# A change to a kernel

A Trainium2 kernel in raw Bass. Each change is traced through the code before it is run; then its result is given, and at the end why.

## The inputs

From the reference program:

~~~python
kernel_name = 'mk_lm_tower_d1_tok_ids512_r4_9d927a'
~~~

The reference program's inputs, by name, type and shape:

~~~text
x: int32 [2, 2048]
L0_tok_weight: float32 [64, 128]
L0_tok_end_ids: int32 [2]
L0_attn_Wq: float32 [8, 16]
L0_attn_Wk: float32 [8, 16]
L0_attn_Wv: float32 [8, 16, 16]
L0_attn_Wm: float32 [128, 128]
L0_ffn_ln_g: float32 [128]
L0_ffn_ln_b: float32 [128]
L0_ffn_w_r: float32 [8, 128]
L0_ffn_b_r: float32 [8]
L0_ffn_W1: float32 [8, 128, 512]
L0_ffn_b1: float32 [8, 512]
L0_ffn_W2: float32 [8, 512, 128]
L0_ffn_b2: float32 [8, 128]
~~~

## The kernel

This version passes the check below. Parts that the changes do not touch are left out, as marked.

~~~python
from contextlib import ExitStack
import numpy as np
import concourse.bass as bass
from concourse import mybir
F32 = mybir.dt.float32
F32R = mybir.dt.float32r
BF16 = mybir.dt.bfloat16
I32 = mybir.dt.int32
ALU = mybir.AluOpType
ACT = mybir.ActivationFunctionType
AX = mybir.AxisListType
P = 128
B, T, D = 2, 2048, 128
SYM = 64
STATES = 3
CLS = STATES * SYM
ROWS = B * CLS
NT = ROWS // P
H, HD = 8, 16
HA = HD + 1
VB = 2 * HA
LOW = 32
KR = LOW + B * H
Q_HI, Q_LO = 2 * LOW, 3 * LOW
E, DH = 8, 512
FT = DH // P
J = T // P
EPS = 1e-5
HALF = 64
PAIRS = H // 2
ABSENT = 1e18
BANK = 512
UNITS = NT * PAIRS
GR = LOW + E
HT = 2 * B
def build(nc, x, weight, end_ids, columns, wv, wm, b_r, w1, ffn_columns, w2, out):
    ctx = ExitStack()
    with ctx:
        def sb(name, shape, dt=F32):
            return ctx.enter_context(nc.sbuf_tensor(name, shape, dt))
        def sem(name):
            return ctx.enter_context(nc.semaphore(name))
        ps = ctx.enter_context(nc.psum_tensor("ps", [P, 8, BANK], F32))
# ... lines 44 to 59 left out
        ident = sb("ident", [P, P])
# ... lines 61 to 64 left out
        iota_part = sb("iota_part", [P, 1])
# ... lines 66 to 72 left out
        before = sb("before", [P, E, E])
        neg_half = sb("neg_half", [P, NT])
        warm = sb("warm", [P, 1])
        warm2 = sb("warm2", [P, 1])
# ... lines 77 to 95 left out
        cls_dram = nc.dram_tensor("cls_dram", [1, B * J * P], BF16).ap()
# ... lines 97 to 106 left out
        h0 = sb("h0", [P, NT, D])
        u_h0 = sb("u_h0", [P, NT, D])
        kq_cols = sb("kq_cols", [P, 4, LOW])
        keys_hl = sb("keys_hl", [P, STATES, SYM], F32R)
        key_side = sb("key_side", [P, STATES, H, SYM], F32R)
        query_side = sb("query_side", [P, ROWS], F32R)
        count = sb("count", [P, B * STATES])
        v_rows = sb("v_rows", [P, STATES * D])
        count_half = sb("count_half", [P, B * STATES, 2])
        v_cnt = sb("v_cnt", [P, STATES, PAIRS, P])
        base_scale = sb("base_scale", [P, NT])
        base_shift = sb("base_shift", [P, NT])
        prob = sb("prob", [P, PAIRS, STATES, ROWS])
        prob_flat = prob[:].rearrange("p k s q -> p (k s q)")
        iota_sym = (prob_flat[:, 0:SYM * B * J // 2].bitcast(BF16)
                    .rearrange("p (c t) -> p c t", c=SYM))
        hot_sym = (prob_flat[:, SYM * B * J // 2:SYM * B * J].bitcast(BF16)
                   .rearrange("p (c t) -> p c t", c=SYM))
        closest = sb("closest", [P, NT, H])
# ... lines 126 to 130 left out
        h1 = sb("h1", [P, NT, D])
        stats3 = sb("stats3", [P, NT, 6])
        mv3 = sb("mv3", [P, NT, 2])
        var3 = sb("var3", [P, NT, 2])
        rstd3 = sb("rstd3", [P, NT, 2])
        hn = sb("hn", [P, NT, D])
        hn_t = sb("hn_t", [P, ROWS])
        hn_hi = sb("hn_hi", [P, ROWS], F32R)
        hn_lo = sb("hn_lo", [P, ROWS], F32R)
        logit = sb("logit", [P, NT, E])
        above = sb("above", [P, NT, E, E])
        tie = xn[:].rearrange("p k d -> p (k d)")[:, 0:NT * E * E].rearrange("p (t o e) -> p t o e", t=NT, o=E)
        rank = sb("rank", [P, NT, E])
        top = sb("top", [P, NT, 1])
        shifted = sb("shifted", [P, NT, E])
        e_exp = sb("e_exp", [P, NT, E])
        chosen = sb("chosen", [P, NT, E])
        gsum = sb("gsum", [P, NT, 1])
        grec = sb("grec", [P, NT, 1])
        gate = sb("gate", [P, NT, P])
        gates_hl = sb("gates_hl", [P, ROWS], F32R)
        term = sb("term", [P, 2, ROWS])
        acc = sb("acc", [P, ROWS])
        gate_bc = sb("gate_bc", [P, 2, ROWS])
        tab = sb("tab", [P, NT, 2, D], F32R)
        w1_flat = w1_f[:].rearrange("p e f -> p (e f)")
        hid = w1_flat[:, 0:2 * FT * ROWS].rearrange("p (k t r) -> p k t r", k=2, t=FT)
        base = w1_flat[:, 2 * FT * ROWS:2 * FT * ROWS + ROWS].rearrange("p (t d) -> p t d", t=NT)
# ... lines 159 to 186 left out
        xnt_ready = sem("xnt_ready")
        twice_ready = sem("twice_ready")
        kq_zero = sem("kq_zero")
        kq_ready = sem("kq_ready")
        row_masks = sem("row_masks")
        query_zero = sem("query_zero")
        batch_rows = sem("batch_rows")
        queryrow_done = sem("queryrow_done")
        query_split = sem("query_split")
        value_zero = sem("value_zero")
        xb_ready = sem("xb_ready")
        moments_done = sem("moments_done")
        side_ready = sem("side_ready")
        last_side = sem("last_side")
        direct_done = sem("direct_done")
        closest_ready = sem("closest_ready")
        turned_done = sem("turned_done")
        square_ready = sem("square_ready")
        near_ready = sem("near_ready")
# ... lines 206 to 225 left out
        o_done = sem("o_done")
        base_coef = sem("base_coef")
        u_ready = sem("u_ready")
        headst_done = sem("headst_done")
        headst_ready = sem("headst_ready")
        heads_ready = sem("heads_ready")
        att_done = sem("att_done")
        att_read = sem("att_read")
        h1_ready = sem("h1_ready")
        base_ready = sem("base_ready")
        baset_done = sem("baset_done")
        baset_ready = sem("baset_ready")
        hn_ready = sem("hn_ready")
        hnt_done = sem("hnt_done")
        hnt_ready = sem("hnt_ready")
        hn_split = sem("hn_split")
        logit_done = sem("logit_done")
        logit_read = sem("logit_read")
        shifted_ready = sem("shifted_ready")
        gexp_ready = sem("gexp_ready")
        gate_zero = sem("gate_zero")
        gate_ready = sem("gate_ready")
        gatet_done = sem("gatet_done")
        gate_split = sem("gate_split")
        w1_hi_ready = sem("w1_hi_ready")
        w1_lo_ready = sem("w1_lo_ready")
        up_done = sem("up_done")
        gelu_ready = sem("gelu_ready")
        down_done = sem("down_done")
# ... lines 255 to 270 left out
        BK_QUERY, BK_KEY = 4, 3
        DIRECT_BANKS = (0, 1)
        TURNED_BANKS = (2, 4, 5)
        NEAR_BANKS = (3, 2, 1)
        O_BANKS = (7, 6)
        CHAIN_BANKS = (3, 0, 3)
        ROUTE_BANKS = (4, 5, 4)
        TILE_COLS = (slice(0, P), slice(P, 2 * P), slice(HALF, HALF + P))
        HOT_RUN = J // 2
        HOT_STEPS = HT * J // HOT_RUN
        Y_GROUPS = B * J // 2
        OUTPUTS = [(0, 1), (1, 1)] + [(g, 2) for g in range(2, Y_GROUPS - 2, 2)] + [(Y_GROUPS - 2, 1), (Y_GROUPS - 1, 1)]
        SMALL = 3
        def heads_parts(i):
            return (1, 3, 4)[i]
        def tile(i):
            return slice(i * P, (i + 1) * P)
        def att_bank(i):
            return CHAIN_BANKS[i]
        def direct_bank(n):
            return ps[:, DIRECT_BANKS[n % 2], 0:CLS * 2]
        def turned_bank(n):
            return ps[:, TURNED_BANKS[n % 3], 0:ROWS]
# ... lines 294 to 317 left out
        def _(pool):
            n = 0
            def step(ins):
                nonlocal n
                n += 1
                ins.then_inc(pool_step, 1)
            def settle():
                pool.wait_ge(pool_step, n)
            G = nc.gpsimd
# ... lines 327 to 372 left out
            G.memset(keys_hl[Q_LO:Q_LO + H].bitcast(F32), -1.0).then_inc(key_zero, 1)
            pool.wait_ge(key_zero, 2)
            G.memset(gate[:], 0.0).then_inc(gate_zero, 1)
            pool.wait_ge(var_ready, 1)
            G.tensor_tensor(rstd[:, 1, 0:2], var[:, 1, 0:2], neg_half[:, 0:2], ALU.pow).then_inc(rstd_ready, 1)
            def low_w1(e):
                pool.wait_ge(w1_hi_ready, e + 1)
                G.tensor_tensor(w1_lo[:, e], w1_f[:, e], w1_hi[:, e].bitcast(F32), ALU.subtract).then_inc(w1_lo_ready, 1)
            def roots(i):
                for k in (1, 0):
                    pool.wait_ge(var3_ready, 2 * i + 2 - k)
                    G.tensor_tensor(rstd3[:, i, k:k + 1], var3[:, i, k:k + 1], neg_half[:, 0:1],
                                    ALU.pow).then_inc(rstd3_ready, 1)
            pool.wait_ge(var_ready, 2)
            G.tensor_tensor(rstd[:, 0], var[:, 0], neg_half[:], ALU.pow).then_inc(rstd_ready, 1)
            def weigh_counts():
                pool.wait_ge(values_copied, 2)
                pool.wait_ge(row_masks, 2)
                step(G.tensor_tensor(count_half[:], count[:].unsqueeze(2)
                                     .to_broadcast([P, B * STATES, 2]), half_of_row[:].unsqueeze(1)
                                     .to_broadcast([P, B * STATES, 2]), ALU.mult))
                settle()
                pool.wait_ge(value_zero, 1)
                for b in range(B):
                    G.tensor_copy(v_cnt[:, :, :, b * VB:(b + 1) * VB].rearrange("p s k (m e) -> p s k m e", m=2)[..., HD],
                                  count_half[:, b * STATES:(b + 1) * STATES].unsqueeze(2)
                                  .to_broadcast([P, STATES, PAIRS, 2])).then_inc(v_ready, 1)
            def weigh_values(b):
                heads_of = [P, PAIRS, 2, HD]
                for st in range(STATES):
                    G.tensor_tensor(v_cnt[:, st, :, b * VB:(b + 1) * VB].rearrange("p k (m e) -> p k m e", m=2)[..., 0:HD],
                                    v_rows[:, st * D:(st + 1) * D].rearrange("p (k m e) -> p k m e", k=PAIRS, m=2),
                                    count_half[:, b * STATES + st].unsqueeze(1).unsqueeze(3).to_broadcast(heads_of),
                                    ALU.mult).then_inc(v_ready, 1)
            weigh_counts()
            weigh_values(0)
            weigh_values(1)
            pool.wait_ge(side_ready, PAIRS - 1)
            pool.wait_ge(last_side, 2)
            for e in range(E):
                low_w1(e)
            for i in range(NT):
                roots(i)
            def sum_up(e):
                pool.wait_ge(term_ready, e + 1)
                if e == 0:
                    pool.wait_ge(baset_ready, 1)
                else:
                    pool.wait_ge(acc_ready, e)
                G.tensor_tensor(acc[:], acc[:], term[:, e % 2], ALU.add).then_inc(acc_ready, 1)
            for e in range(E - 2):
                sum_up(e)
        @block.scalar
        def _(act):
            act.dma_start(ends_i[:], end_ids.to_broadcast([P, 2])).then_inc(end_in, 16)
            act.dma_start(cols[:], columns).then_inc(cols_in, 16)
            for dst, src in ((wm_sb[:], wm), (br_row[:], b_r.to_broadcast([P, E])), (ffn_cols[:], ffn_columns)):
                act.dma_start(dst, src).then_inc(small_in, 16)
            act.wait_ge(ident_ready, 2)
            nc.scalar.activation(warm[:], iota_part[:], ACT.Exp, scale=-1.0)
            act.wait_ge(query_zero, 1)
            act.wait_ge(row_masks, 1)
            nc.scalar.activation(query_side[0:KR].rearrange("p (b q) -> p b q", b=B),
                                 batch_of_row[0:KR].unsqueeze(2).to_broadcast([KR, B, CLS]), ACT.Copy).then_inc(batch_rows, 1)
            act.wait_ge(xf_ready, 1)
            nc.scalar.activation(x_b[:], x_f[:].rearrange("p b j -> p (b j)"), ACT.Copy).then_inc(xb_ready, 1)
            nc.scalar.activation(v_cnt[:, :, :, B * VB:P].rearrange("p s k n -> p (s k) n"),
                                 ident[:, 0:P - B * VB].unsqueeze(1).to_broadcast([P, STATES * PAIRS, P - B * VB]),
                                 ACT.Copy, scale=0.0).then_inc(value_zero, 1)
            for n, (a, z) in enumerate(((0, 2), (2, 3))):
                act.wait_ge(h0_done, n + 1)
                nc.scalar.activation(h0[:, a:z], ps[:, BK_H0, a * D:z * D].rearrange("p (t d) -> p t d", d=D),
                                     ACT.Copy).then_inc(h0_ready, 1)
            def high_w1(e):
                act.wait_ge(w1_in[e // 2], 16)
                nc.scalar.activation(w1_hi[:, e], w1_f[:, e], ACT.Copy).then_inc(w1_hi_ready, 1)
            def squares(n):
                k, st = n // STATES, n % STATES
                act.wait_ge(turned_done, n + 1)
                nc.scalar.activation(prob[:, k, st], turned_bank(n), ACT.Square, scale=0.5).then_inc(square_ready, 1)
            def spread_near(i):
                act.wait_ge(closest_ready, PAIRS * (i + 1))
                nc.scalar.activation(near[:, i], closest[:, i].unsqueeze(2).to_broadcast([P, H, SYM]), ACT.Square,
                                     scale=0.5).then_inc(near_ready, 1)
            def exps(i, k):
                act.wait_ge(shift_ready, i * PAIRS + k + 1)
                p = prob[:, k, :, tile(i)]
                nc.scalar.activation(p, p, ACT.Exp, scale=-1.0).then_inc(prob_ready, 1)
            def turn_heads(i):
                act.wait_ge(headst_done, i + 1)
                nc.scalar.activation(heads_t[:, i], ps[:, att_bank(i), 2 * P:3 * P], ACT.Copy).then_inc(headst_ready, 1)
            def take_residual(i):
                act.wait_ge(att_done, i + 1)
                nc.scalar.activation(h1[:, i], ps[:, att_bank(i), 3 * P:4 * P], ACT.Copy).then_inc(h1_ready, 1)
            def take_rows(i):
                act.wait_ge(hnt_done, i + 1)
                nc.scalar.activation(hn_t[:, tile(i)], ps[:, ROUTE_BANKS[i], 0:P], ACT.Identity, scale=g_col,
                                     bias=b_col).then_inc(hnt_ready, 1)
            for e in range(E):
                high_w1(e)
            def residual_base(i):
                if i == 0:
                    act.wait_ge(base_coef, 1)
                nc.scalar.activation(u_h0[:, i], h0[:, i], ACT.Identity, scale=base_scale[:, i:i + 1],
                                     bias=base_shift[:, i:i + 1]).then_inc(u_ready, 1)
            for i in range(NT):
                residual_base(i)
            act.wait_ge(clsrow_done, 1)
            nc.scalar.activation(cls_row[:], ps[0:B * J, BK_CNT, 384:512], ACT.Copy).then_inc(clsrow_ready, 1)
            act.wait_ge(keyrow_done, 1)
            nc.scalar.activation(query_side[Q_HI:Q_LO + H].rearrange("p (b q) -> p b q", b=B),
                                 ps[Q_HI:Q_LO + H, BK_KEY, 0:CLS].unsqueeze(1).to_broadcast([Q_LO + H - Q_HI, B, CLS]),
                                 ACT.Copy).then_inc(query_split, 1)
            def spread_keys(h):
                act.wait_ge(key_split, 2)
                nc.scalar.activation(key_side[:, :, h], keys_hl[:].bitcast(F32), ACT.Copy,
                                     scale=head_of_row[:, h:h + 1]).then_inc(last_side, 1)
            spread_keys(H - 2)
            spread_keys(H - 1)
# ... lines 492 to 494 left out
            act.wait_ge(count_done, 1)
            nc.scalar.activation(count[:], ps[:, BK_CNT, 256:256 + B * STATES], ACT.Copy).then_inc(values_copied, 1)
            act.wait_ge(v_done, 1)
            nc.scalar.activation(v_rows[:], ps[:, BK_QV, 0:STATES * D], ACT.Copy).then_inc(values_copied, 1)
            for n in range(2, 5):
                squares(n)
# ... lines 501 to 507 left out
            exps(0, 3)
            spread_near(2)
            for k in range(PAIRS):
                exps(1, k)
            exps(2, 0)
            exps(2, 1)
            turn_heads(0)
            exps(2, 2)
            exps(2, 3)
            take_residual(0)
            turn_heads(1)
            take_rows(0)
            take_residual(1)
            turn_heads(2)
            take_rows(1)
            take_residual(2)
            take_rows(2)
            act.wait_ge(shifted_ready, 1)
            nc.scalar.activation(e_exp[:], shifted[:], ACT.Exp).then_inc(gexp_ready, 1)
            nc.scalar.activation(warm2[:], iota_part[:], ACT.Gelu)
            act.wait_ge(small_in, 16 * SMALL)
            def take_gates(e):
                act.wait_ge(gateb_done, e + 1)
                if e >= 2:
                    act.wait_ge(term_ready, e - 1)
                nc.scalar.activation(gate_bc[:, e % 2], ps[:, 6, 0:ROWS], ACT.Copy).then_inc(gateb_ready, 1)
            for e in range(E):
                for f in range(FT):
                    n = e * FT + f
                    act.wait_ge(up_done, n + 1)
                    if e >= 2:
                        act.wait_ge(down_done, n - 2 * FT + 1)
                    nc.scalar.activation(hid[:, e % 2, f], ps[:, n % 4, 0:ROWS], ACT.Gelu,
                                         bias=b1_col[:, e, f:f + 1]).then_inc(gelu_ready, 1)
                    if e == 2 and f == 0:
                        act.wait_ge(baset_done, 1)
                        nc.scalar.activation(acc[:], ps[:, 6, 0:ROWS], ACT.Copy).then_inc(baset_ready, 1)
                    if e >= 2 and f == (2 if e == 2 else 1):
                        take_gates(e - 2)
            take_gates(E - 2)
            take_gates(E - 1)
            for g in range(Y_GROUPS):
                act.wait_ge(y_done, g + 1)
                nc.scalar.activation(y[:, g * 2 // J, g * 2 % J:g * 2 % J + 2],
                                     ps[:, (g + NT) % 8, :].rearrange("p (j k d) -> p j k d", j=2, k=2)[:, :, 0],
                                     ACT.Copy).then_inc(y_hi, 1)
        @block.vector
        def _(dve):
            n = 0
            def step(ins):
                nonlocal n
                n += 1
                ins.then_inc(dve_step, 1)
            def settle():
                dve.wait_ge(dve_step, n)
            V = nc.vector
# ... lines 564 to 570 left out
            V.tensor_reduce(batch_of_row[:], ident[:].rearrange("p (j b h) -> p b j h", b=B, h=H), AX.XY,
                            ALU.add).then_inc(row_masks, 1)
            settle()
            for s, k in ((1, 1), (2, 0)):
# ... lines 575 to 580 left out
            V.tensor_tensor(gather[:], ident[0:SYM, 0:SYM].unsqueeze(1).to_broadcast(blocks),
                            end_hot[:].unsqueeze(2).to_broadcast(blocks), ALU.add).then_inc(gather_ready, 1)
            dve.wait_ge(xf_ready, 1)
            step(V.tensor_scalar(code0[:], x_f[:], ends_f[:, 0:1], 2.0, ALU.is_equal, ALU.mult))
# ... lines 585 to 590 left out
            for b in range(B):
                V.tensor_tensor_scan(local[:, b, ::-1], no_end[:, b, ::-1], code[:, b, ::-1], 0.0,
                                     ALU.mult, ALU.add).then_inc(total_ready, 1)
            def hot_symbols(b):
                half = slice(b * J, (b + 1) * J)
                V.tensor_tensor(hot_sym[:, :, half], x_b[:, half].unsqueeze(1).to_broadcast([P, SYM, J]),
                                iota_sym[:, :, half], ALU.is_equal).then_inc(hot_ready, 1)
            dve.wait_ge(xb_ready, 1)
            hot_symbols(0)
            dve.wait_ge(total_done, 1)
            step(V.tensor_copy(total_row[:], ps[0:B, BK_CNT, 0:P]))
            settle()
            step(V.tensor_scalar(total_none[:], total_row[:], 0.0, None, ALU.is_equal))
            settle()
            V.tensor_tensor_scan(carry_row[:, 0:P][:, ::-1], total_none[:, ::-1], total_row[:, ::-1], 0.0,
                                 ALU.mult, ALU.add).then_inc(carry_ready, 1)
            def moments(src, i, st, m):
                step(V.bn_stats(st[:, i], src))
                settle()
                step(V.bn_aggr(m[:, i], st[:, i]))
                settle()
            dve.wait_ge(h0_ready, 1)
            for i in range(2):
                V.bn_stats(stats[:, i], h0[:, i]).then_inc(moments_done, 1)
            dve.wait_ge(carry_done, 1)
            step(V.tensor_copy(carry[:], ps[:, BK_XNT, 2 * P:2 * P + B]))
            settle()
            for b in range(B):
                step(V.tensor_tensor_scan(final[:, b, ::-1], no_end[:, b, ::-1], code[:, b, ::-1],
                                          carry[:, b:b + 1], ALU.mult, ALU.add))
# ... lines 621 to 625 left out
            settle()
            V.tensor_scalar(var[:, 1, 0:2], mv[:, 0:2, 1], 1.0 + EPS, EPS * EPS, ALU.mult, ALU.add).then_inc(var_ready, 1)
            dve.wait_ge(iota_ready, 2)
            codes = [P, J, B, STATES]
# ... lines 630 to 633 left out
            for i in range(2):
                V.tensor_scalar(xn[:, i], h0[:, i], mv[:, i, 0:1], rstd[:, 1, i:i + 1], ALU.subtract,
                                ALU.mult).then_inc(xn_ready, 1)
            dve.wait_ge(cols_in, 16)
            dve.wait_ge(mask_ready, 1)
            dve.wait_ge(kq_zero, 1)
            V.tensor_scalar(kq_cols[:, 0:2, 0:B * H].rearrange("p g (b h) -> p g b h", b=B),
                            head_mask[:].unsqueeze(1).unsqueeze(1).to_broadcast([P, 2, B, H]), wk_col, None,
                            ALU.mult).then_inc(kq_ready, 1)
            V.tensor_scalar(kq_cols[:, 2:4, 0:H], head_mask[:].unsqueeze(1).to_broadcast([P, 2, H]), wq_col, None,
                            ALU.mult).then_inc(kq_ready, 1)
            dve.wait_ge(wv_in, 16)
            V.tensor_tensor(wv_diag[:].rearrange("p (h e) -> p h e", h=H), wv_rows[:].unsqueeze(1).to_broadcast([P, H, HD]),
# ... lines 647 to 676 left out
            def residual_coefficients():
                dve.wait_ge(rstd_ready, 2)
                step(V.tensor_scalar(base_scale[:], rstd[:, 0], 1.0, None, ALU.add))
                V.scalar_tensor_tensor(out=base_shift[:], in0=mv[:, :, 0], scalar=-1.0, in1=rstd[:, 0], op0=ALU.mult,
                                       op1=ALU.mult).then_inc(base_coef, 1)
# ... lines 682 to 690 left out
            def query_low():
                dve.wait_ge(query_split, 1)
                V.tensor_tensor(query_side[Q_LO:Q_LO + H].rearrange("p (b q) -> p b q", b=B),
                                ps[Q_LO:Q_LO + H, BK_KEY, 0:CLS].unsqueeze(1).to_broadcast([H, B, CLS]),
                                query_side[Q_LO:Q_LO + H].bitcast(F32).rearrange("p (b q) -> p b q", b=B),
                                ALU.subtract).then_inc(query_split, 1)
            def spread_keys(k):
                pair = [P, STATES, 2, SYM]
                V.tensor_tensor(key_side[:, :, 2 * k:2 * k + 2], keys_hl[:].bitcast(F32).unsqueeze(2).to_broadcast(pair),
                                head_of_row[:, 2 * k:2 * k + 2].unsqueeze(1).unsqueeze(3).to_broadcast(pair),
                                ALU.mult).then_inc(side_ready, 1)
            def closest_keys(i, k):
                n = i * PAIRS + k
                dve.wait_ge(direct_done, n + 1)
                V.tensor_reduce(closest[:, i, 2 * k:2 * k + 2],
                                direct_bank(n).rearrange("p (s m c) -> p m s c", s=STATES, m=2), AX.XY, ALU.min,
                                apply_absolute_value=True).then_inc(closest_ready, 1)
            def shift(i, k):
                dve.wait_ge(square_ready, STATES * (k + 1))
                dve.wait_ge(neart_done, i + 1)
                p = prob[:, k, :, tile(i)]
                V.tensor_tensor(p, p, ps[:, NEAR_BANKS[i], k * P:(k + 1) * P].unsqueeze(1).to_broadcast([P, STATES, P]),
                                ALU.subtract).then_inc(shift_ready, 1)
            def class_ids():
                for t, a, z, own, first in ((0, 0, P, 1, 0), (1, 0, HALF, 1, P), (1, HALF, P, 0, -1), (2, 0, HALF, 0, -1),
                                            (2, HALF, P, 1, -HALF), (3, 0, P, 1, HALF)):
                    step(V.tensor_scalar(hot_id[a:z, t:t + 1], iota_part[a:z], float(own), float(first), ALU.mult,
                                         ALU.add))
            def normalise_heads(i):
                dve.wait_ge(o_done, PAIRS * (i + 1))
                o = (ps[:, O_BANKS[i % 2]].rearrange("p (k n) -> p k n", k=PAIRS)[:, :, 0:B * VB]
                     .rearrange("p k (b m e) -> p b k m e", b=B, m=2))
                rows = ((0, P, i // 2),) if i != 1 else ((0, HALF, 0), (HALF, P, 1))
                for a, z, b in rows:
                    step(V.reciprocal(rden[a:z, i], o[a:z, b, :, :, HD]))
                settle()
                for a, z, b in rows:
                    V.tensor_tensor(heads[a:z, i], o[a:z, b, :, :, 0:HD], rden[a:z, i].unsqueeze(3)
                                    .to_broadcast([z - a, PAIRS, 2, HD]), ALU.mult).then_inc(heads_ready, 1)
            def residual(i):
                dve.wait_ge(att_done, i + 1)
                dve.wait_ge(h1_ready, i + 1)
                moments(h1[:, i], i, stats3, mv3)
                V.tensor_scalar(var3[:, i, 1:2], mv3[:, i, 1:2], 1.0 + EPS, EPS * EPS, ALU.mult, ALU.add).then_inc(var3_ready, 1)
                V.tensor_scalar(var3[:, i, 0:1], mv3[:, i, 1:2], EPS, None, ALU.add).then_inc(var3_ready, 1)
            def double_norm(i):
                dve.wait_ge(rstd3_ready, 2 * i + 1)
                V.tensor_scalar(hn[:, i], h1[:, i], mv3[:, i, 0:1], rstd3[:, i, 1:2], ALU.subtract, ALU.mult).then_inc(hn_ready, 1)
            def split_rows(i):
                c = slice(i * P, (i + 1) * P)
                dve.wait_ge(hnt_ready, i + 1)
                V.tensor_copy(hn_hi[:, c], hn_t[:, c]).then_inc(hn_split, 1)
                dve.wait_ge(hn_split, 2 * i + 1)
                V.tensor_tensor(hn_lo[:, c], hn_t[:, c], hn_hi[:, c].bitcast(F32), ALU.subtract).then_inc(hn_split, 1)
            def read_logits(i):
                dve.wait_ge(logit_done, i + 1)
                V.tensor_tensor(logit[:, i], ps[:, ROUTE_BANKS[i], P:P + E], br_row[:], ALU.add).then_inc(logit_read, 1)
            def base_rows(i):
                dve.wait_ge(rstd3_ready, 2 * i + 2)
                step(V.tensor_scalar(w_ln[:, i], h1[:, i], mv3[:, i, 0:1], rstd3[:, i, 0:1], ALU.subtract, ALU.mult))
                settle()
                V.tensor_tensor(base[:, i], h1[:, i], w_ln[:, i], ALU.add).then_inc(base_ready, 1)
            spread_keys(0)
            query_low()
# ... lines 755 to 758 left out
                closest_keys(u // PAIRS, u % PAIRS)
            for k in range(PAIRS):
                shift(0, k)
                closest_keys(2, k)
            for k in range(PAIRS):
                shift(1, k)
            normalise_heads(0)
            for k in range(PAIRS):
                shift(2, k)
            dve.wait_ge(small_in, 16 * SMALL)
            residual(0)
            normalise_heads(1)
            double_norm(0)
            normalise_heads(2)
            residual(1)
            split_rows(0)
            double_norm(1)
            residual(2)
            read_logits(0)
            split_rows(1)
            double_norm(2)
            read_logits(1)
            base_rows(0)
            split_rows(2)
            read_logits(2)
            base_rows(1)
            dve.wait_ge(logit_read, NT)
            step(V.tensor_reduce(top[:, :, 0], logit[:], AX.X, ALU.max))
            settle()
            V.tensor_tensor(shifted[:], logit[:], top[:].to_broadcast([P, NT, E]), ALU.subtract).then_inc(shifted_ready, 1)
            pairs = [P, NT, E, E]
            other = logit[:].unsqueeze(2).to_broadcast(pairs)
            own = logit[:].unsqueeze(3).to_broadcast(pairs)
            step(V.tensor_tensor(tie, other, own, ALU.is_equal))
            step(V.tensor_tensor(above[:], other, own, ALU.is_gt))
            settle()
            step(V.tensor_tensor(tie, tie, before[:].unsqueeze(1).to_broadcast(pairs), ALU.mult))
            settle()
            step(V.tensor_tensor(above[:], above[:], tie, ALU.add))
            settle()
            step(V.tensor_reduce(rank[:], above[:], AX.X, ALU.add))
            settle()
            dve.wait_ge(gexp_ready, 1)
            step(V.scalar_tensor_tensor(out=chosen[:], in0=rank[:], scalar=2.0, in1=e_exp[:], op0=ALU.is_lt,
                                        op1=ALU.mult))
            settle()
            step(V.tensor_reduce(gsum[:, :, 0], chosen[:], AX.X, ALU.add))
            settle()
            step(V.reciprocal(grec[:], gsum[:]))
            settle()
            dve.wait_ge(gate_zero, 1)
            twice = [P, NT, 2, E]
            V.tensor_tensor(gate[:, :, 0:2 * LOW].rearrange("p t (g e) -> p t g e", e=LOW)[:, :, :, 0:E], chosen[:].unsqueeze(2).to_broadcast(twice),
                            grec[:].unsqueeze(3).to_broadcast(twice), ALU.mult).then_inc(gate_ready, 1)
            def weigh(e, rows=slice(0, ROWS)):
                dve.wait_ge(down_done, FT * (e + 1))
                dve.wait_ge(gateb_ready, e + 1)
                if e >= 2:
                    dve.wait_ge(acc_ready, e - 1)
                V.scalar_tensor_tensor(out=term[:, e % 2, rows], in0=ps[:, 4 + e % 2, rows],
                                       scalar=b2_col[:, e:e + 1], in1=gate_bc[:, e % 2, rows],
                                       op0=ALU.add, op1=ALU.mult).then_inc(term_ready, 1)
            def one_hot(g):
                t, j = g // (J // HOT_RUN), g % (J // HOT_RUN) * HOT_RUN
                dve.wait_ge(clsall_in, 16)
                k = t // 2 * J + j
                V.tensor_scalar(hot[:, t, j:j + HOT_RUN], cls_all[:, k:k + HOT_RUN],
                                hot_id[:, t:t + 1], None, ALU.is_equal).then_inc(hot_out, 1)
            base_rows(2)
            dve.wait_ge(pick_zero, 1)
            V.tensor_copy(pick[0:LOW], ident[0:LOW, 0:E]).then_inc(pick_ready, 1)
            V.tensor_copy(pick[LOW:GR], ident[LOW:GR, LOW:GR]).then_inc(pick_ready, 1)
            dve.wait_ge(gatet_done, NT)
            V.tensor_copy(gates_hl[:], ps[:, 6, 0:ROWS]).then_inc(gate_split, 1)
            dve.wait_ge(gate_split, 1)
            V.tensor_tensor(gates_hl[LOW:GR], ps[LOW:GR, 6, 0:ROWS], gates_hl[LOW:GR].bitcast(F32),
                            ALU.subtract).then_inc(gate_split, 1)
            class_ids()
            settle()
# ... lines 838 to 857 left out
        def _(pe):
            M = nc.tensor.matmul
# ... lines 860 to 862 left out
            def embed(i):
                return M(ps[:, BK_H0, i * D:(i + 1) * D], gathered[:, TILE_COLS[i]], emb[:], start=True, stop=True)
# ... lines 865 to 897 left out
            def values():
                pe.wait_ge(diag_ready, 1)
                pe.wait_ge(twice_ready, 1)
                for st in range(STATES):
                    mm = M(ps[:, BK_QV, st * D:(st + 1) * D], xn_twice[:, st].rearrange("p m c -> p (m c)"), wv_diag[:],
                           start=True, stop=True)
                mm.then_inc(v_done, 1)
            def wait_side(k):
                if k < PAIRS - 1:
                    pe.wait_ge(side_ready, k + 1)
                else:
                    pe.wait_ge(last_side, 2)
            def direct(n):
                i, k = n // PAIRS, n % PAIRS
                if i == 0:
                    wait_side(k)
                if n == 0:
                    pe.wait_ge(query_split, 2)
                    pe.wait_ge(batch_rows, 1)
                if n >= 2:
                    pe.wait_ge(closest_ready, n - 1)
                M(direct_bank(n), query_side[:, tile(i)],
                  key_side[:, :, 2 * k:2 * k + 2].rearrange("p s m c -> p s (m c)"), start=True,
                  stop=True).then_inc(direct_done, 1)
            def turned(n):
                k, st = n // STATES, n % STATES
                wait_side(k)
                if n >= 3:
                    pe.wait_ge(square_ready, n - 2)
                elif n == 1:
                    pe.wait_ge(h0_ready, 2)
                elif n == 2:
                    pe.wait_ge(twice_ready, 1)
                M(turned_bank(n), key_side[:, st, 2 * k:2 * k + 2].rearrange("p m c -> p (m c)"), query_side[:],
                  start=True, stop=True).then_inc(turned_done, 1)
            def turn_near(i):
                pe.wait_ge(near_ready, i + 1)
                if i == 0:
                    pe.wait_ge(key_split, 2)
                elif i == 1:
                    pe.wait_ge(square_ready, PAIRS * STATES - 2)
                for k in range(PAIRS):
                    mm = nc.tensor.transpose(ps[:, NEAR_BANKS[i], k * P:(k + 1) * P],
                                             near[:, i, 2 * k:2 * k + 2].rearrange("p m c -> p (m c)"), ident[:])
                mm.then_inc(neart_done, 1)
            def weighted(i, k):
                pe.wait_ge(prob_ready, i * PAIRS + k + 1)
                if i == 0 and k == 0:
                    pe.wait_ge(clsrow_ready, 1)
                    pe.wait_ge(v_ready, B + B * STATES)
                if k == 0 and i >= 2:
                    pe.wait_ge(heads_ready, heads_parts(i - 2))
                for st in range(STATES):
                    mm = M(ps[:, O_BANKS[i % 2], k * P:(k + 1) * P], prob[:, k, st, tile(i)], v_cnt[:, st, k],
                           start=(st == 0), stop=(st == STATES - 1))
                mm.then_inc(o_done, 1)
            def turn_back(i):
                pe.wait_ge(heads_ready, heads_parts(i))
                if i == 0:
                    pe.wait_ge(shift_ready, PAIRS)
                nc.tensor.transpose(ps[:, att_bank(i), 2 * P:3 * P], heads[:, i].rearrange("p k m d -> p (k m d)"),
                                    ident[:]).then_inc(headst_done, 1)
            def output(i):
                pe.wait_ge(headst_ready, i + 1)
                if i == 0:
                    pe.wait_ge(small_in, 16 * SMALL)
                pe.wait_ge(u_ready, i + 1)
                M(ps[:, att_bank(i), 3 * P:4 * P], heads_t[:, i], wm_sb[:], start=True, stop=False)
                M(ps[:, att_bank(i), 3 * P:4 * P], ident[:], u_h0[:, i], start=False, stop=True).then_inc(att_done, 1)
            def turn_rows(i):
                pe.wait_ge(hn_ready, i + 1)
                if i == 2:
                    pe.wait_ge(logit_read, 1)
                nc.tensor.transpose(ps[:, ROUTE_BANKS[i], 0:P], hn[:, i], ident[:]).then_inc(hnt_done, 1)
            def route(i):
                pe.wait_ge(hnt_ready, i + 1)
                M(ps[:, ROUTE_BANKS[i], P:P + E], hn_t[:, i * P:(i + 1) * P], wr_t, start=True, stop=True).then_inc(logit_done, 1)
# ... lines 975 to 981 left out
                turned(n)
            turn_near(1)
            for k in range(PAIRS):
                weighted(0, k)
            turn_near(2)
            weighted(1, 0)
            weighted(1, 1)
            turn_back(0)
            weighted(1, 2)
            output(0)
            weighted(1, 3)
            weighted(2, 0)
            weighted(2, 1)
            weighted(2, 2)
            turn_back(1)
            weighted(2, 3)
            output(1)
            turn_rows(0)
            turn_back(2)
            route(0)
            output(2)
            turn_rows(1)
            route(1)
            def up(e, f, rows=slice(0, ROWS)):
                k = e * FT + f
                pe.wait_ge(w1_lo_ready, e + 1)
                if k >= 4:
                    pe.wait_ge(gelu_ready, k - 3)
                dst = ps[:, k % 4, rows]
                c = slice(f * P, (f + 1) * P)
                M(dst, w1_hi[:, e, c], hn_hi[:, rows], start=True, stop=False)
                M(dst, w1_hi[:, e, c], hn_lo[:, rows], start=False, stop=False)
                return M(dst, w1_lo[:, e, c], hn_hi[:, rows], start=False, stop=True)
            def down(e, f):
                if f == 0:
                    pe.wait_ge(w2_in[e // 2], 32)
                    if e >= 2:
                        pe.wait_ge(term_ready, e - 1)
                pe.wait_ge(gelu_ready, FT * e + f + 1)
                M(ps[:, 4 + e % 2, 0:ROWS], w2_f[:, e, f], hid[:, e % 2, f], start=(f == 0),
                  stop=(f == FT - 1)).then_inc(down_done, 1)
            def gates(e):
                if e >= 1:
                    pe.wait_ge(gateb_ready, e)
                else:
                    pe.wait_ge(baset_ready, 1)
                    pe.wait_ge(pick_ready, 2)
                M(ps[:, 6, 0:ROWS], pick[:, e:e + 1].to_broadcast([P, P]), gates_hl[:], start=True,
                  stop=True).then_inc(gateb_done, 1)
# ... lines 1031 to 1040 left out
            def turn_base():
                pe.wait_ge(gate_split, 2)
                pe.wait_ge(base_ready, NT)
                for i in range(NT):
                    mm = nc.tensor.transpose(ps[:, 6, i * P:(i + 1) * P], base[:, i], ident[:])
                mm.then_inc(baset_done, 1)
            def turn_gates():
                pe.wait_ge(gate_ready, 1)
                for i in range(NT):
                    nc.tensor.transpose(ps[:, 6, i * P:(i + 1) * P], gate[:, i], ident[:]).then_inc(gatet_done, 1)
            for e in range(1, E):
                for f in range(FT):
# ... lines 1053 to 1090 left out
def kernel(**inputs):
# ... lines 1092 to 1109 left out
    for name, a in laid.items():
        a = np.ascontiguousarray(a)
        arrays[f"in_{name}"] = a
        args.append(nc.dram_tensor(f"in_{name}", a.shape, mybir.dt.from_np(a.dtype), kind="ExternalInput").ap())
    args.append(nc.dram_tensor("out_y", (B, T, D), F32, kind="ExternalOutput").ap())
# ... lines 1115 to 1118 left out
~~~

## The check

Each version is built for the chip and then run in the instruction-level simulator with its race detector on. The run must end, and the outputs must be finite and agree with the reference within bounds. A version can fail by a data race, a semaphore race, a deadlock, NaN or inf, wrong values, a read of memory that it has not written, or a refusal by the build. The simulator fills memory that was never written with NaN and refuses most reads of bytes that still belong to an earlier tile.

## Change 1, to the kernel above

~~~diff
--- before.py
+++ after.py
@@ -113,7 +113,7 @@
         count = sb("count", [P, B * STATES])
         v_rows = sb("v_rows", [P, STATES * D])
         count_half = sb("count_half", [P, B * STATES, 2])
-        v_cnt = sb("v_cnt", [P, STATES, PAIRS, P])
+        v_cnt = sb("v_cnt", [P, STATES, PAIRS, B * VB])
         base_scale = sb("base_scale", [P, NT])
         base_shift = sb("base_shift", [P, NT])
         prob = sb("prob", [P, PAIRS, STATES, ROWS])
@@ -141,12 +141,11 @@
         above = sb("above", [P, NT, E, E])
         tie = xn[:].rearrange("p k d -> p (k d)")[:, 0:NT * E * E].rearrange("p (t o e) -> p t o e", t=NT, o=E)
         rank = sb("rank", [P, NT, E])
-        top = sb("top", [P, NT, 1])
-        shifted = sb("shifted", [P, NT, E])
-        e_exp = sb("e_exp", [P, NT, E])
-        chosen = sb("chosen", [P, NT, E])
-        gsum = sb("gsum", [P, NT, 1])
-        grec = sb("grec", [P, NT, 1])
+        pair_half = sb("pair_half", [P, NT, E])
+        pair_logit = sb("pair_logit", [P, NT, E])
+        pair_sum = sb("pair_sum", [P, NT, 1])
+        pair_gap = sb("pair_gap", [P, NT, E])
+        pair_tanh = sb("pair_tanh", [P, NT, E])
         gate = sb("gate", [P, NT, P])
         gates_hl = sb("gates_hl", [P, ROWS], F32R)
         term = sb("term", [P, 2, ROWS])
@@ -193,7 +192,6 @@
         batch_rows = sem("batch_rows")
         queryrow_done = sem("queryrow_done")
         query_split = sem("query_split")
-        value_zero = sem("value_zero")
         xb_ready = sem("xb_ready")
         moments_done = sem("moments_done")
         side_ready = sem("side_ready")
@@ -232,6 +230,7 @@
         att_done = sem("att_done")
         att_read = sem("att_read")
         h1_ready = sem("h1_ready")
+        mean_read = sem("mean_read")
         base_ready = sem("base_ready")
         baset_done = sem("baset_done")
         baset_ready = sem("baset_ready")
@@ -241,8 +240,8 @@
         hn_split = sem("hn_split")
         logit_done = sem("logit_done")
         logit_read = sem("logit_read")
-        shifted_ready = sem("shifted_ready")
-        gexp_ready = sem("gexp_ready")
+        gap_ready = sem("gap_ready")
+        tanh_ready = sem("tanh_ready")
         gate_zero = sem("gate_zero")
         gate_ready = sem("gate_ready")
         gatet_done = sem("gatet_done")
@@ -392,7 +391,6 @@
                                      .to_broadcast([P, B * STATES, 2]), half_of_row[:].unsqueeze(1)
                                      .to_broadcast([P, B * STATES, 2]), ALU.mult))
                 settle()
-                pool.wait_ge(value_zero, 1)
                 for b in range(B):
                     G.tensor_copy(v_cnt[:, :, :, b * VB:(b + 1) * VB].rearrange("p s k (m e) -> p s k m e", m=2)[..., HD],
                                   count_half[:, b * STATES:(b + 1) * STATES].unsqueeze(2)
@@ -436,9 +434,6 @@
                                  batch_of_row[0:KR].unsqueeze(2).to_broadcast([KR, B, CLS]), ACT.Copy).then_inc(batch_rows, 1)
             act.wait_ge(xf_ready, 1)
             nc.scalar.activation(x_b[:], x_f[:].rearrange("p b j -> p (b j)"), ACT.Copy).then_inc(xb_ready, 1)
-            nc.scalar.activation(v_cnt[:, :, :, B * VB:P].rearrange("p s k n -> p (s k) n"),
-                                 ident[:, 0:P - B * VB].unsqueeze(1).to_broadcast([P, STATES * PAIRS, P - B * VB]),
-                                 ACT.Copy, scale=0.0).then_inc(value_zero, 1)
             for n, (a, z) in enumerate(((0, 2), (2, 3))):
                 act.wait_ge(h0_done, n + 1)
                 nc.scalar.activation(h0[:, a:z], ps[:, BK_H0, a * D:z * D].rearrange("p (t d) -> p t d", d=D),
@@ -462,7 +457,7 @@
                 act.wait_ge(headst_done, i + 1)
                 nc.scalar.activation(heads_t[:, i], ps[:, att_bank(i), 2 * P:3 * P], ACT.Copy).then_inc(headst_ready, 1)
             def take_residual(i):
-                act.wait_ge(att_done, i + 1)
+                act.wait_ge(mean_read, i + 1)
                 nc.scalar.activation(h1[:, i], ps[:, att_bank(i), 3 * P:4 * P], ACT.Copy).then_inc(h1_ready, 1)
             def take_rows(i):
                 act.wait_ge(hnt_done, i + 1)
@@ -514,17 +509,15 @@
             turn_heads(0)
             exps(2, 2)
             exps(2, 3)
+            nc.scalar.activation(warm2[:], iota_part[:], ACT.Gelu)
             take_residual(0)
             turn_heads(1)
             take_rows(0)
+            turn_heads(2)
             take_residual(1)
-            turn_heads(2)
             take_rows(1)
             take_residual(2)
             take_rows(2)
-            act.wait_ge(shifted_ready, 1)
-            nc.scalar.activation(e_exp[:], shifted[:], ACT.Exp).then_inc(gexp_ready, 1)
-            nc.scalar.activation(warm2[:], iota_part[:], ACT.Gelu)
             act.wait_ge(small_in, 16 * SMALL)
             def take_gates(e):
                 act.wait_ge(gateb_done, e + 1)
@@ -534,6 +527,9 @@
             for e in range(E):
                 for f in range(FT):
                     n = e * FT + f
+                    if n == 2:
+                        act.wait_ge(gap_ready, 1)
+                        nc.scalar.activation(pair_tanh[:], pair_gap[:], ACT.Tanh).then_inc(tanh_ready, 1)
                     act.wait_ge(up_done, n + 1)
                     if e >= 2:
                         act.wait_ge(down_done, n - 2 * FT + 1)
@@ -604,11 +600,6 @@
             settle()
             V.tensor_tensor_scan(carry_row[:, 0:P][:, ::-1], total_none[:, ::-1], total_row[:, ::-1], 0.0,
                                  ALU.mult, ALU.add).then_inc(carry_ready, 1)
-            def moments(src, i, st, m):
-                step(V.bn_stats(st[:, i], src))
-                settle()
-                step(V.bn_aggr(m[:, i], st[:, i]))
-                settle()
             dve.wait_ge(h0_ready, 1)
             for i in range(2):
                 V.bn_stats(stats[:, i], h0[:, i]).then_inc(moments_done, 1)
@@ -729,12 +720,15 @@
                                     .to_broadcast([z - a, PAIRS, 2, HD]), ALU.mult).then_inc(heads_ready, 1)
             def residual(i):
                 dve.wait_ge(att_done, i + 1)
-                dve.wait_ge(h1_ready, i + 1)
-                moments(h1[:, i], i, stats3, mv3)
+                V.bn_stats(stats3[:, i], ps[:, att_bank(i), 3 * P:4 * P]).then_inc(mean_read, 1)
+                dve.wait_ge(mean_read, i + 1)
+                step(V.bn_aggr(mv3[:, i], stats3[:, i]))
+                settle()
                 V.tensor_scalar(var3[:, i, 1:2], mv3[:, i, 1:2], 1.0 + EPS, EPS * EPS, ALU.mult, ALU.add).then_inc(var3_ready, 1)
                 V.tensor_scalar(var3[:, i, 0:1], mv3[:, i, 1:2], EPS, None, ALU.add).then_inc(var3_ready, 1)
             def double_norm(i):
                 dve.wait_ge(rstd3_ready, 2 * i + 1)
+                dve.wait_ge(h1_ready, i + 1)
                 V.tensor_scalar(hn[:, i], h1[:, i], mv3[:, i, 0:1], rstd3[:, i, 1:2], ALU.subtract, ALU.mult).then_inc(hn_ready, 1)
             def split_rows(i):
                 c = slice(i * P, (i + 1) * P)
@@ -765,11 +759,11 @@
             normalise_heads(0)
             for k in range(PAIRS):
                 shift(2, k)
+            normalise_heads(1)
             dve.wait_ge(small_in, 16 * SMALL)
             residual(0)
-            normalise_heads(1)
+            normalise_heads(2)
             double_norm(0)
-            normalise_heads(2)
             residual(1)
             split_rows(0)
             double_norm(1)
@@ -783,9 +777,6 @@
             read_logits(2)
             base_rows(1)
             dve.wait_ge(logit_read, NT)
-            step(V.tensor_reduce(top[:, :, 0], logit[:], AX.X, ALU.max))
-            settle()
-            V.tensor_tensor(shifted[:], logit[:], top[:].to_broadcast([P, NT, E]), ALU.subtract).then_inc(shifted_ready, 1)
             pairs = [P, NT, E, E]
             other = logit[:].unsqueeze(2).to_broadcast(pairs)
             own = logit[:].unsqueeze(3).to_broadcast(pairs)
@@ -798,18 +789,21 @@
             settle()
             step(V.tensor_reduce(rank[:], above[:], AX.X, ALU.add))
             settle()
-            dve.wait_ge(gexp_ready, 1)
-            step(V.scalar_tensor_tensor(out=chosen[:], in0=rank[:], scalar=2.0, in1=e_exp[:], op0=ALU.is_lt,
+            step(V.scalar_tensor_tensor(out=pair_logit[:], in0=rank[:], scalar=2.0, in1=logit[:], op0=ALU.is_lt,
                                         op1=ALU.mult))
-            settle()
-            step(V.tensor_reduce(gsum[:, :, 0], chosen[:], AX.X, ALU.add))
-            settle()
-            step(V.reciprocal(grec[:], gsum[:]))
-            settle()
+            step(V.tensor_scalar(pair_half[:], rank[:], 2.0, 0.5, ALU.is_lt, ALU.mult))
+            settle()
+            step(V.tensor_reduce(pair_sum[:, :, 0], pair_logit[:], AX.X, ALU.add))
+            settle()
+            V.scalar_tensor_tensor(out=pair_gap[:], in0=pair_sum[:].to_broadcast([P, NT, E]), scalar=-0.5, in1=logit[:],
+                                   op0=ALU.mult, op1=ALU.add).then_inc(gap_ready, 1)
+            dve.wait_ge(tanh_ready, 1)
             dve.wait_ge(gate_zero, 1)
             twice = [P, NT, 2, E]
-            V.tensor_tensor(gate[:, :, 0:2 * LOW].rearrange("p t (g e) -> p t g e", e=LOW)[:, :, :, 0:E], chosen[:].unsqueeze(2).to_broadcast(twice),
-                            grec[:].unsqueeze(3).to_broadcast(twice), ALU.mult).then_inc(gate_ready, 1)
+            step(V.scalar_tensor_tensor(out=pair_half[:], in0=pair_tanh[:], scalar=1.0, in1=pair_half[:], op0=ALU.add, op1=ALU.mult))
+            settle()
+            V.tensor_copy(gate[:, :, 0:2 * LOW].rearrange("p t (g e) -> p t g e", e=LOW)[:, :, :, 0:E],
+                          pair_half[:].unsqueeze(2).to_broadcast(twice)).then_inc(gate_ready, 1)
             def weigh(e, rows=slice(0, ROWS)):
                 dve.wait_ge(down_done, FT * (e + 1))
                 dve.wait_ge(gateb_ready, e + 1)
@@ -948,7 +942,7 @@
                 if k == 0 and i >= 2:
                     pe.wait_ge(heads_ready, heads_parts(i - 2))
                 for st in range(STATES):
-                    mm = M(ps[:, O_BANKS[i % 2], k * P:(k + 1) * P], prob[:, k, st, tile(i)], v_cnt[:, st, k],
+                    mm = M(ps[:, O_BANKS[i % 2], k * P:k * P + B * VB], prob[:, k, st, tile(i)], v_cnt[:, st, k],
                            start=(st == 0), stop=(st == STATES - 1))
                 mm.then_inc(o_done, 1)
             def turn_back(i):
@@ -988,16 +982,14 @@
             weighted(1, 1)
             turn_back(0)
             weighted(1, 2)
+            weighted(1, 3)
             output(0)
-            weighted(1, 3)
-            weighted(2, 0)
-            weighted(2, 1)
-            weighted(2, 2)
+            for k in range(PAIRS):
+                weighted(2, k)
             turn_back(1)
-            weighted(2, 3)
             output(1)
+            turn_back(2)
             turn_rows(0)
-            turn_back(2)
             route(0)
             output(2)
             turn_rows(1)
~~~

### Trace

1. Hunks in order.
 - `v_cnt`: last dimension P → `B * VB` = 68.
 - `top`, `shifted`, `e_exp`, `chosen`, `gsum`, `grec` go; `pair_half`, `pair_logit`, `pair_sum`, `pair_gap`, `pair_tanh` come.
 - Semaphores: `value_zero` goes, `mean_read` comes, `shifted_ready`/`gexp_ready` become `gap_ready`/`tanh_ready`.
 - Pool: the `value_zero` wait goes. ACT: the zero fill of `v_cnt` goes.
 - ACT: `take_residual` waits on `mean_read`; the warm Gelu is earlier; `turn_heads(2)` precedes `take_residual(1)`; Exp becomes Tanh at n == 2.
 - DVE: `moments` goes; `bn_stats` reads PSUM; `double_norm` waits `h1_ready`; `normalise_heads(1)` and `(2)` move; the gate arithmetic changes.
 - PE: `weighted` writes 68 columns; `weighted(1,3)`, `output(0)`, `weighted(2,3)` and `turn_back(2)` are reordered.

2. Does `v_cnt` keep an unwritten element? For b = 0 and 1, columns b*34 to b*34+33 split into m = 2, e = 17. `weigh_values` writes e 0:16 and the count copy writes e = 16, for all three states and four pairs. That covers 68 columns. The removed ACT fill touched only columns 68:128, and its one printed wait goes with it. PE waits `v_ready, B + B * STATES` = 8, which is 2 copies plus 6 products.

3. Do the narrower matmuls fit? Output is `k * P:k * P + B * VB`, so 0:68, 128:196, 256:324 and 384:452, all in one bank. The rhs `v_cnt[:, st, k]` is [128, 68]. `normalise_heads` reads `[:, :, 0:B * VB]`, exactly those columns. A start in one k clears the bank's written-bits, but each k finishes its three matmuls before the next begins, so no open sum is lost.

4. `bn_stats` on `ps[:, att_bank(i), 3 * P:4 * P]`: one fp32 PSUM input of 128 elements, output in SBUF. The Trainium skill allows VectorE one PSUM tensor input. DVE waits `att_done, i + 1` first. Could ACT read the same bank meanwhile? `take_residual(i)` waits `mean_read, i + 1`, incremented by that `bn_stats`, so the two reads are serial. `mean_read` also orders `bn_aggr` after `stats3`, and `settle()` orders `mv3` before `var3`. `double_norm` now reads `h1` behind `h1_ready, i + 1`; `base_rows(i)` comes later on DVE for every i.

5. Deadlock walk.
 - PE runs `turn_back(0)` (heads_ready 1), `weighted(1,2)`, `weighted(1,3)` (o_done 8), then `output(0)` (headst_ready 1 from ACT `turn_heads(0)`).
 - ACT then runs `exps(2,2)` and `exps(2,3)`. Their shifts precede `normalise_heads(1)` on DVE, so `weighted(2,k)` proceeds to o_done 12.
 - DVE `normalise_heads(1)` gives heads_ready 3 and `residual(0)` gives mean_read 1. ACT copies `h1[:, 0]`.
 - PE `turn_back(1)` gives headst_done 2, ACT `turn_heads(1)`, PE `output(1)`. DVE `normalise_heads(2)` gives heads_ready 4, PE `turn_back(2)` gives headst_done 3.
 - `double_norm(0)` gives hn_ready 1, then `turn_rows(0)`, `take_rows(0)`, `turn_heads(2)`, `route(0)` and `output(2)` on headst_ready 3.
 - DVE `residual(1)` needed only att_done 2, so ACT `take_residual(1)` runs, then `double_norm(1)`, `turn_rows(1)`, `take_rows(1)`. `residual(2)` needs att_done 3, already issued. No cycle.

6. Bank 3: can the earlier `turn_back(2)` write it while tile 0 is still read? `att_bank(0)` and `att_bank(2)` are both 3. DVE's `bn_stats` of tile 0 is finished, because `normalise_heads(2)` follows the `mean_read` wait and PE waits heads_ready 4. For ACT, PE has passed `output(1)`, which waits `headst_ready` 2. That increment belongs to `turn_heads(1)`, issued after `take_residual(0)` on ACT. The Trainium skill states that the ScalarE queue is strict FIFO and that engine-attached updates fire on completion. The printed kernel already leans on this kind of cover: `base_scale` is published to ACT by the next DVE instruction's `base_coef`. The write is ordered behind the read.

7. Bank 0 for tile 1: PE `output(1)` follows headst_ready 2, so `turn_heads(1)` has read. Both tile 1 residual reads finish before hn_ready 2, since `double_norm(1)` waits h1_ready 2.

8. Bank 3 for tile 2: `output(2)` follows headst_ready 3 and hn_ready 1, so the older reads are done. What covers ACT `take_residual(2)` before the FFN's `up(0, 3)` writes bank 3? Formerly DVE `residual(2)` waited h1_ready 3, hence `hn_split` 4 from `split_rows(1)` implied that ACT's read was complete. Now `split_rows(1)` implies only the `bn_stats`. `hn_ready` 3 and all of `hn_split` 6 still imply h1_ready 3, through `double_norm(2)`. The issue of `up` for expert 0, which has a `rows` parameter, is in left-out lines 1031 to 1040. A partial-row `up` into bank 3 before `turn_rows(2)` would lose its cover; the printed lines do not show one.

9. Gate arithmetic. Take the two top logits a and b, rank < 2. `pair_logit` keeps a and b and zeroes the rest, `pair_sum` = a + b, `pair_gap` for a is a − (a + b)/2 = (a − b)/2. Then 0.5·(1 + tanh((a − b)/2)) is a's two-way softmax weight. An unchosen expert has `pair_half` = 0, so its gate is 0. Accuracy: tanh's table is generated to 4 ULP, against 400 for exp.

10. Ordering in that chain. `pair_logit` and `pair_half` are two steps followed by `settle()`; the reduce is settled before `pair_gap`. ACT waits gap_ready 1, DVE waits tanh_ready 1. The in-place `pair_half` update is settled before the copy to `gate`. The copy's shape [P, NT, 2, E] matches the old product's output. `to_broadcast([P, NT, E])` starts from [P, NT, 1], legal by shape.

11. Can Tanh at n == 2 close a cycle? ACT needs up_done 1 and 2 first. `turn_gates` waits `gate_ready`, but it is defined just before `for e in range(1, E)`, while expert 0's ups precede that loop, so they are issued before any call to it. `pair_gap` depends on logits only, never on a Gelu. An `up` needing gelu_ready 3 waits on ACT, which waits on DVE, which completes alone.

12. Space shrinks: `v_cnt` loses 12 × 60 × 4 = 2880 bytes per partition, far more than the new small tiles add.

13. Weighing. The riskiest printed access is `turn_back(2)` into bank 3, closed by `pe.wait_ge(headst_ready, i + 1)` in `output(1)` with ACT's FIFO order. The residual risk is a data race in bank 3 from an early partial `up`, resting on unseen lines. Values, waits and shapes agree in everything printed, so the forecast is a pass.

Verdict before the run: it passes the check (chance of passing: 73 in 100).

### Result

The version failed with a data race.

~~~text
PsumBankConflict: PSUM bank conflict (core 0): PE WRITE(ps) and the earlier DVE READ(ps) both use PSUM bank 4, partitions 0-31, and nothing orders them: the earlier instruction is DVE instruction #112 and engine PE is only synchronized with DVE instructions through #111.
Prior Instruction I-696 : DVE TensorTensor wait:S[logit_done]>=3 out=[dt.float32@logit_set+16:[[24, 128], [1, 8]]] in=[dt.float32@ps_set+2176:[[4096, 128], [1, 8]], dt.float32@br_row_set:[[8, 128], [1, 8]]] op=AluOpType.add  update:S[logit_read]++1
Current Instruction I-1080 :  PE Matmult wait:S[gelu_ready]>=1 out=[dt.float32@ps_set+2048:[[4096, 128], [1, 384]]] in=[dt.float32@w1_f_set:[[4096, 128], [1, 384]], dt.float32@w2_f_set:[[4096, 128], [1, 128]]] start_tensor_calc=True stop_tensor_calc=False tile_size=(128, 128) tile_position=(0, 0)  update:S[down_done]++1
~~~

## Trying a fix

PE instruction I-1080 is `down(0, 0)`: it waits gelu_ready 1 and writes `ps[:, 4 + e % 2, 0:ROWS]`, bank 4. DVE #112, I-696, is `read_logits(2)`, which waits logit_done 3 and reads `ROUTE_BANKS[2]`, also bank 4. PE knows DVE only through #111. Formerly ACT waited `shifted_ready`, raised after `read_logits(2)`, before its first expert Gelu, so gelu_ready 1 carried that read to PE. The change moved ACT's wait, now `gap_ready`, to `n == 2`; the Gelus for n 0 and 1 precede it. With both left in bank 4, a repair has to put the last logit read before the first `down`. Waiting `logit_read` NT on PE there keeps the early Gelus, which moving ACT's wait back would undo. It also covers `read_logits(1)` in bank 5 for expert 1.

~~~diff
--- before.py
+++ after.py
@@ -1008,4 +1008,6 @@
                 if f == 0:
                     pe.wait_ge(w2_in[e // 2], 32)
+                    if e == 0:
+                        pe.wait_ge(logit_read, NT)
                     if e >= 2:
                         pe.wait_ge(term_ready, e - 1)
~~~

`logit_read` reaches 3 only when `read_logits(2)` completes, so bank 4 is free before `down(0, 0)`. No cycle should form: that read needs logit_done 3 from `route(2)`, likely ahead of `down` on PE, and nothing before it on DVE waits for a `down` or an expert Gelu. The main risk is another access that leaned on the old `shifted_ready` wait in left-out lines; the printed alias of `hid` over `w1_f` stays covered through rstd3_ready. A pass is likely. Chance of passing: 87 in 100.

The patched version passed the check.

The run confirms that the added order removes the reported conflict and closes no cycle; the patched version was not run on a chip. The patch cures the fault and keeps the early Gelus. It gives up only an overlap of `down(0, 0)`, and of the PE instructions queued behind it, with the last logit read. The place of `route(2)` ahead of `down` was a guess at left-out lines, marked likely. Bank 5 was already covered: `down(1, 0)` waits `gelu_ready` 5, behind the `gap_ready` wait.

## Why change 1 failed

The deciding rule is in the message and in the Trainium skill's PSUM page: two engines may not use one bank and quadrant unordered. Before the change the order of `read_logits(2)` before `down(0, 0)` came through ACT, since DVE's `dve.wait_ge(logit_read, NT)` came ahead of `shifted_ready`. On a chip an overlap raises `PSUM_COLLISION`, and an early matmul write would also replace logits not yet read, so a chip can be harmed too.

The trace in hindsight. Step 11 is where it went wrong. It examined the moved ACT wait only for a cycle: "Can Tanh at n == 2 close a cycle?". It never asked what the removed `act.wait_ge(shifted_ready, 1)` had ordered for consumers of `gelu_ready`. Step 1 recorded the semaphore swap as a rename, and step 13 then declared that "waits" agree. Steps 6 to 8 went through banks 3 and 0, and the logit reads in banks 4 and 5 were not weighed. Step 13 therefore named bank 3 as the riskiest place and the only residual risk, which was wrong. Step 11's phrase that DVE "completes alone" is false as well: `read_logits(2)` waits for a count that PE raises in `route(2)`.

The printed code was enough to raise the question, although the place of the `down(0, 0)` call in PE's queue is in left-out lines. The bank numbers in `down` and in `ROUTE_BANKS` are both printed. `turn_rows(2)` waits only `logit_read, 1`, which covers the first logit read and not the third.

Step 8's possible bank 3 race was not reported, and the patched version passes.

To carry over. When a wait on one engine is removed or moved later in its queue, take each semaphore that engine raises in the gap and check, for every consumer that touches a reused PSUM bank or other reused memory, whether the earlier accesses that it may not overlap are still ordered before it.
